# A change to a kernel

A Trainium2 kernel in raw Bass. Each change is traced through the code before it is run; then its result is given, and at the end why.

## The inputs

The reference program's inputs, by name, type and shape:

~~~text
x: float32 [2048, 128]
adj: float32 [2048, 2048]
L0_gnn_W_proj: float32 [128, 128]
L0_gnn_b_proj: float32 [128]
L0_gnn_W_gcn: float32 [128, 128]
L0_gnn_b_gcn: float32 [128]
L0_ffn_Wg: float32 [128, 8]
L0_ffn_bg: float32 [8]
L0_ffn_bias: float32 [8]
L0_ffn_W1: float32 [8, 128, 256]
L0_ffn_b1: float32 [8, 256]
L0_ffn_W2: float32 [8, 256, 128]
L0_ffn_b2: float32 [8, 128]
L1_gnn_w: float32 [128, 128]
L1_ffn_ln1_w: float32 [128]
L1_ffn_ln2_w: float32 [128]
L1_ffn_wq: float32 [128, 128]
L1_ffn_wk: float32 [64, 128]
L1_ffn_wv: float32 [64, 128]
L1_ffn_wo: float32 [128, 128]
L1_ffn_router_w: float32 [8, 128]
L1_ffn_w1: float32 [8, 341, 128]
L1_ffn_w2: float32 [8, 128, 341]
L1_ffn_w3: float32 [8, 341, 128]
~~~

## The kernel

This version passes the check below. Parts that the changes do not touch are left out, as marked.

~~~python
from contextlib import ExitStack
import concourse.bass as bass
from concourse import mybir
F32 = mybir.dt.float32
F16 = mybir.dt.float16
BF16 = mybir.dt.bfloat16
I32 = mybir.dt.int32
ALU = mybir.AluOpType
ACT = mybir.ActivationFunctionType
AX_X = mybir.AxisListType.X
P = 128
T = 2048
D = 128
NT = T // P
CW = 512
NC = T // CW
TPC = CW // P
NEG = -1e30
# ... lines 19 to 22 left out
E0 = 8
H0 = 256
K0 = H0 // P
# ... lines 26 to 30 left out
HD = 32
SX = 32.0
SW = 256.0
SH = 8.0
SQ = 8.0
STAGE = 99
class Chain:
    def __init__(self, eng, sem):
        self.eng, self.sem, self.done, self.here = eng, sem, 0, 0
        self.base = 0
    def __call__(self, ins):
        ins.then_inc(self.sem, 1)
        self.here += 1
        self.eng.wait_ge(self.sem, self.base + self.here)
    def turn(self, i, per):
        if self.here:
            self.done += self.here
            self.here = 0
        self.base = i * per + self.done
    def turn_ends(self, per):
        assert self.here == per, (self.here, per)
        self.here = 0
    def loop_ends(self, turns, per):
        self.done += turns * per
        self.base = self.done
def program(nc, x_in, adj_t, adj_in, w_proj, b_proj, w_gcn, b_gcn, f0_wg, f0_bg, f0_bias, f0_w1, f0_b1,
            f0_w2, f0_b2, g1_w, ln1, ln2, wq, wk, wv, wo, w_router, f1_w1, f1_w2, f1_w3, cos_t, sin_t, out):
    with ExitStack() as ctx:
        def sb(name, shape, dt=F32):
            return ctx.enter_context(nc.sbuf_tensor(name, shape, dt))
        def sem(name):
            return ctx.enter_context(nc.semaphore(name))
        A = sb("A", [P, NT, T])
        x = sb("x", [P, NT, D])
        xn = sb("xn", [P, NT, D])
        G = sb("G", [P, NT, D])
        R = sb("R", [P, 5 * T])
        xT = sb("xT", [P, T])
        ident = sb("ident", [P, P])
        ones = sb("ones", [P, 32])
        ones_b = sb("ones_b", [P, 32], BF16)
        neg_half = sb("neg_half", [P, NT])
        rev = sb("rev", [P, NT, 8])
        wmat = sb("wmat", [P, 3, P])
        cols = sb("cols", [P, 8])
        wg32 = sb("wg32", [P, 8])
        wg16 = sb("wg16", [P, 2, 8], F16)
        gbias = sb("gbias", [P, 2, 8])
        b2_sb = sb("b2_sb", [8, D])
        bst = sb("bst", [P, NT, 6])
        mv = sb("mv", [P, NT, 2])
        ve = sb("ve", [P, NT])
        rstd = sb("rstd", [P, NT])
        rd = sb("rd", [P, NT])
        dis = sb("dis", [P, NT])
        lg = xT[:, 0:10 * NT * 8].rearrange("p (n t e) -> p n t e", n=10, e=8)
# ... lines 87 to 92 stand in the diff
        mbuf = R[:, FB * T:(FB + 1) * T].bitcast(BF16).rearrange("p (b t) -> p b t", b=2)
        h2T = R[:, 4 * T:5 * T]
        asum = h2T
        a_row, f_row, e_row, c_row = (R[:, n * T:(n + 1) * T] for n in range(4))
        rT = xT[:, 0:2 * CW].rearrange("p (b t) -> p b t", b=2)
        gen = xT[:, 2 * CW:2 * CW + 8]
        thr, bit, cand, ge = (gen[:, n:n + 1].bitcast(I32) for n in range(4))
# ... lines 100 to 118 stand in the diff
        hagg = R[:, 0:2 * CW].rearrange("p (b t) -> p b t", b=2)
        zs = R[:, 2 * CW:4 * CW].rearrange("p (b t) -> p b t", b=2)
        ez = R[:, 4 * CW:6 * CW].rearrange("p (b t) -> p b t", b=2)
        cos_sb = R[:, 2 * T:3 * T]
        sin_sb = R[:, 3 * T:4 * T]
        o = 4 * T
        wq32, wk32, wv32, wo32, wr32 = (R[:, o + a:o + b] for a, b in ((0, 128), (128, 192), (192, 256), (256, 384), (384, 392)))
        o += 392
        watt = R[:, o:o + 456].bitcast(F16).rearrange("p (s n) -> p s n", s=2)
# ... lines 128 to 131 left out
        Qs = AF[:, 0:NH * T // 2].bitcast(F16).rearrange("p (h t) -> p h t", h=NH)
        a = NH * T // 2
# ... lines 134 to 183 left out
        lg1 = G[:, :, :].rearrange("p t d -> p (t d)")[:, 0:10 * NT * 8].rearrange("p (n t e) -> p n t e", n=10, e=8)
        th, tl = xT16[:, 0:T], xT16[:, T:2 * T]
        ps = ctx.enter_context(nc.psum_tensor("ps", [P, 8, CW], F32))
# ... lines 187 to 190 left out
        s_const = sem("constants_made")
        s_cpool = sem("pool_steps")
        s_dve = sem("vector_steps")
# ... lines 194 to 213 left out
        s_x1 = sem("gnn0_added")
        s_asum = sem("adj_tiles_summed")
        s_degc = sem("deg_columns")
        s_degv = sem("deg_plus_one")
        s_dis = sem("deg_isqrt_ready")
        s_xhi = sem("x_high_ready")
        s_xlo = sem("x_low_ready")
        s_wg = sem("gate_weights_split")
        s_gate = sem("gate_product")
        s_diff = sem("top_difference_ready")
        s_ediff = sem("exp_difference_ready")
# ... lines 225 to 230 stand in the diff
        s_hlo = sem("hidden0_low")
        s_y0 = sem("expert0_output")
        s_add0 = sem("expert0_added")
# ... lines 234 to 239 stand in the diff
        g_tanh = sem("general_filtered")
        g_row = sem("general_rows_selected")
        g_tr = sem("general_transposed")
        g_cp = sem("general_transposed_copied")
        g_feat = sem("general_features_ready")
        g_mm = sem("general_multiplied")
# ... lines 246 to 285 left out
        s_comb1 = sem("combine1_ready")
# ... lines 287 to 306 left out
        count = len(max_units(0))
        neg_done.append(count)
        for c in range(NC):
            todo = max_units(c + 1) if c + 1 < NC else []
            n = TPC * (c + 1)
            per_step = -(-len(todo) // n)
            for turn, (_, j) in enumerate([step for step in steps if step[0] == c]):
                units_at[(c, j)] = todo[turn * per_step:(turn + 1) * per_step]
                if turn == 3 and c:
# ... lines 316 to 321 stand in the diff
            (wmat[:, 2, :], g1_w), (cols[:, 1:2], b_gcn), (cols[:, 2:3], ln1), (cols[:, 3:4], ln2),
            (wg32[:, :], f0_wg), (gbias[:, 0, :], f0_bg.partition_broadcast(P)),
            (gbias[:, 1, :], f0_bias.partition_broadcast(P)), (b2_sb[:, :], f0_b2),
        ]
# ... lines 326 to 331 stand in the diff
                w = slice(TPC * g, TPC * g + TPC)
                sp.dma_start(x[:, w, :], x_in[:, w, :]).then_inc(s_x[g], 16)
            for j in range(NT):
                sp.dma_start(A[:, j, :], adj_t[j]).then_inc(s_A[j], 16)
            def load_expert0(s, e):
                sp.dma_start(st_w1[:, s, :], f0_w1[bass.ds(e, 1), :, :].rearrange("a p h -> (a p) h")).then_inc(s_ld0[s], 16)
                sp.dma_start(st_w2[:, s, :, :], f0_w2[bass.ds(e, 1), :, :, :].rearrange("a p k d -> (a p) k d")).then_inc(s_ld0[s], 16)
                sp.dma_start(st_b1[:, s, :], f0_b1[bass.ds(e, 1), :, :].rearrange("a p k -> (a p) k")).then_inc(s_ld0[s], 16)
            with many_entries(sp):
                sp.dma_start(a_row, adj_in[0]).then_inc(g_load, 16)
                with sp.Fori(1, NT) as i:
                    sp.wait_ge(g_sq, i)
                    sp.dma_start(a_row, adj_in[bass.ds(i, 1), :, :].rearrange("a p t -> (a p) t")).then_inc(g_load, 16)
                sp.wait_ge(g_mm, 4 * NT + 2)
            if STAGE >= 2:
                sp.wait_ge(s_aggp, NT)
                sp.wait_ge(s_cntp, NT)
                load_expert0(0, 0)
# ... lines 350 to 356 stand in the diff
                for dst, src in ((cos_sb, cos_t), (sin_sb, sin_t)):
                    for h in range(NH):
                        sp.dma_start(dst[HD * h:HD * h + HD, :], src).then_inc(s_attw, 16)
                for dst, src in ((wq32, wq), (wk32, wk), (wv32, wv), (wo32, wo), (wr32, w_router)):
                    sp.dma_start(dst, src).then_inc(s_attw, 16)
            def load_expert1(s, e):
                sp.dma_start(v13[:, s, 0, :], f1_w1[bass.ds(e, 1), :, :].rearrange("a p h -> (a p) h")).then_inc(s_ld1[s], 16)
                sp.dma_start(v13[:, s, 1, :], f1_w3[bass.ds(e, 1), :, :].rearrange("a p h -> (a p) h")).then_inc(s_ld1[s], 16)
                sp.dma_start(v2[:, s, 0:2, :], f1_w2[bass.ds(e, 1), 0:2 * P, :].rearrange("a (k p) d -> (a p) k d", p=P)
                             ).then_inc(s_ld1[s], 16)
                sp.dma_start(v2[0:KS1[2][1], s, 2, :], f1_w2[bass.ds(e, 1), 2 * P:H1, :].rearrange("a p d -> (a p) d")
                             ).then_inc(s_ld1[s], 16)
            if STAGE >= 4:
                for half in range(2):
                    w = slice(2 * CW * half, 2 * CW * half + 2 * CW)
                    for done, src, dst, heads, order in ((s_qlo, q16, Qs, NH, (0, 1, 0)), (s_klo, k16, Ks, NKV, (0, 0, 1))):
                        sp.wait_ge(done, 2 * half + 2)
                        for n, part in enumerate(order):
                            for h in range(heads):
                                sp.dma_start(dst[HD * n:HD * n + HD, h, w], src[HD * h:HD * h + HD, part, w]
                                             ).then_inc(s_stack[half], 16)
                load_expert1(0, 0)
                load_expert1(1, 1)
                with sp.Fori(1, E1 // 2) as i:
                    for s in range(2):
                        sp.wait_ge(s_y1, (2 * i + s - 1) * NC + 2)
                        load_expert1(s, 2 * i + s)
                for g in range(NC):
                    sp.wait_ge(s_add1, (E1 - 1) * NC + g + 1 + 2)
                    sp.dma_start(out[:, TPC * g:TPC * g + TPC, :], x[:, TPC * g:TPC * g + TPC, :]).then_inc(s_out, 16)
                sp.wait_ge(s_out, 16 * NC)
            else:
                if STAGE == 1:
                    sp.wait_ge(s_x1, NC)
                elif STAGE == 2:
                    sp.wait_ge(s_add0, E0 * NC + 2)
                else:
                    sp.wait_ge(s_x3, NC)
                sp.dma_start(out, x[:, :, :]).then_inc(s_out, 16)
                sp.wait_ge(s_out, 16)
        @block.gpsimd
        def _(pool):
# ... lines 399 to 403 left out
            pool.affine_select(out=ident[:, :], in_=ident[:, :], compare_op=ALU.not_equal, fill=1.0, base=0,
                               pattern=[[-1, P]], channel_multiplier=1).then_inc(s_const, 1)
            pool.iota(rev[:, :, :], pattern=[[0, NT], [-1, 8]], base=8, channel_multiplier=0,
                      allow_small_or_imprecise_dtypes=True).then_inc(s_const, 1)
# ... lines 408 to 414 left out
            pool.wait_ge(s_A[0], 16)
            for j in range(1, NT):
                pool.wait_ge(s_A[j], 16)
                pool.tensor_tensor(asum, A[:, 0, :] if j == 1 else asum, A[:, j, :], ALU.add).then_inc(s_asum, 1)
                pool.wait_ge(s_asum, j)
# ... lines 420 to 425 stand in the diff
                return
            pool.wait_ge(s_dis, 1)
            for g in range(NC):
                w = slice(TPC * g, TPC * g + TPC)
                pool.wait_ge(s_var, 2 * NC + g + 1)
                chain(pool.tensor_tensor(rstd[:, w], ve[:, w], neg_half[:, 0:TPC], ALU.pow))
                pool.tensor_tensor(rd[:, w], rstd[:, w], dis[:, w], ALU.mult).then_inc(s_rstd, 1)
            if STAGE < 4:
# ... lines 434 to 437 left out
            chain(pool.affine_select(out=mask_ts[:, :], in_=mask_ts[:, :], compare_op=ALU.is_ge, fill=NEG, base=0,
                                     pattern=[[-1, P]], channel_multiplier=1))
            chain(pool.affine_select(out=mask_st[:, :], in_=mask_st[:, :], compare_op=ALU.is_ge, fill=NEG, base=0,
# ... lines 441 to 459 left out
        def _(act):
# ... lines 461 to 464 left out
            act.wait_ge(s_first, 16 * len(first))
            for g in range(NC):
                act.wait_ge(s_h2p, g + 1)
                act.activation(h2T[:, CW * g:CW * g + CW], ps[:, 4 + g, :], ACT.Tanh, bias=cols[:, 0:1]).then_inc(s_h2, 1)
# ... lines 469 to 471 left out
            def features(done):
                for g in range(NC):
                    act.activation(xT[:, CW * g:CW * g + CW], ps[:, g, :], ACT.Relu, bias=cols[:, 1:2]).then_inc(done, 1)
# ... lines 475 to 477 left out
            with many_entries(act):
                with act.Fori(0, NT) as i:
                    act.wait_ge(g_sq, i + 1)
                    act.activation(f_row, f_row, ACT.Tanh).then_inc(g_tanh, 1)
                    for q in range(4):
                        act.wait_ge(g_tr, 4 * i + q + 1)
                        act.wait_ge(g_mm, 4 * i + q + 1)
                        act.activation(rT[:, q % 2, :], ps[:, 6 + q % 2, :], ACT.Copy).then_inc(g_cp, 1)
                act.wait_ge(g_mm, 4 * NT + 2)
                features(g_feat)
            def high_parts(n):
                g = n % NC
                act.wait_ge(s_tr, NC + n + 1)
                act.activation(xh[:, CW * g:CW * g + CW], ps[:, n % 2 + 6, :], ACT.Copy, scale=SX).then_inc(s_xhi, 1)
            if STAGE < 2:
# ... lines 493 to 526 stand in the diff
                act.wait_ge(s_agg1, c + 1)
                if c >= 2:
                    act.wait_ge(s_z, c - 1)
                act.activation(hagg[:, c % 2, :], ps[:, c, :], ACT.Copy).then_inc(s_hagg, 1)
            def elu_exp(c):
                act.wait_ge(s_zn, c + 1)
                act.activation(ez[:, c % 2, :], ez[:, c % 2, :], ACT.Exp).then_inc(s_ez, 1)
# ... lines 534 to 538 left out
            if STAGE < 4:
                return
            def high1(n, bank):
                g = n % NC
                act.wait_ge(s_tr1, n + 1)
                act.activation(th[:, CW * g:CW * g + CW], ps[:, bank, :], ACT.Copy, scale=SX).then_inc(s_thi, 1)
            for g in range(NC):
                high1(g, 6 + g % 2)
            for g in range(NC):
                w = slice(CW * g, CW * g + CW)
                act.wait_ge(s_qr, g + 1)
                act.activation(q16[:, 0, w], rope[:, 2, :], ACT.Copy).then_inc(s_qhi, 1)
                act.wait_ge(s_vp, g + 1)
                act.activation(V[:, TPC * g:TPC * g + TPC, :].rearrange("p t d -> p (t d)"), ps[:, 4 + g % 2, 0:TPC * NKV * HD],
                               ACT.Copy, scale=1.0 / (SX * SW)).then_inc(s_V, 1)
                act.wait_ge(s_kr, g + 1)
                act.activation(k16[:, 0, w], rope[0:NKV * HD, 5, :], ACT.Copy).then_inc(s_khi, 1)
            for n, (c, j) in enumerate(steps):
                t0 = max(0, P * (j - TPC * c))
                for pair in range(2):
# ... lines 559 to 561 left out
                    act.activation(Pb[:, n % 2, 2 * pair:2 * pair + 2, t0:CW], ps[:, 2 * pair:2 * pair + 2, t0:CW], ACT.Exp,
                                   scale=1.0 / (SQ * SQ * float(HD) ** 0.5)).then_inc(s_p, 1)
                if last_step(c, j):
                    act.wait_ge(s_pv, n + 1)
                    act.activation(o_sb, ps[:, 6, :], ACT.Copy).then_inc(s_od, 1)
# ... lines 567 to 569 left out
            act.activation(lg1[:, 2], lg1[:, 1], ACT.Exp).then_inc(s_re, 1)
            act.sem_inc(s_silu, 2)
            def silu(i, u):
# ... lines 573 to 576 left out
                act.activation(silu_sb[0:rows, u % 2, :], ps[0:rows, u % 2, :], ACT.Silu, scale=1.0 / (SX * SW)).then_inc(s_silu, 1)
            def high_hidden(i, u):
# ... lines 579 to 582 left out
                act.activation(g_hi[0:rows, gg % 2, k, :], g32[0:rows, u % 4, :], ACT.Copy).then_inc(s_ghi, 1)
# ... lines 584 to 593 left out
        def _(pe):
# ... lines 595 to 598 left out
            pe.wait_ge(s_const, 1)
# ... lines 600 to 602 left out
            pe.wait_ge(s_first, 16 * len(first))
            for g in range(NC):
                pe.wait_ge(s_pre_ev, g + 1)
                pe.matmul(ps[:, 4 + g, :], wmat[:, 0, :], xT[:, CW * g:CW * g + CW], start=True, stop=True).then_inc(s_h2p, 1)
# ... lines 607 to 626 left out
            pe.transpose(ps[0:1, 6, 0:P], cnt[:, 0:1], ident[:, :]).then_inc(s_cmT, 1)
            with many_entries(pe):
                pe.sem_inc(g_mm, 2)
# ... lines 630 to 643 left out
            for g in range(NC):
# ... lines 645 to 647 left out
                if g >= 2:
                    pe.wait_ge(s_x1, g - 1)
                for q in range(TPC):
                    t = TPC * g + q
                    last = pe.transpose(ps[:, 6 + g % 2, P * q:P * q + P], xT[:, P * t:P * t + P], ident[:, :])
                last.then_inc(s_ftr, 1)
            def degrees():
                pe.wait_ge(s_asum, NT - 1)
                for t in range(NT):
                    last = pe.matmul(ps[:, 5, t:t + 1], asum[:, P * t:P * t + P], ones[:, 0:1], start=True, stop=True)
                last.then_inc(s_degc, 1)
            if STAGE < 2:
                return
            for g in range(NC):
                pe.wait_ge(s_xn, NC + g + 1)
# ... lines 663 to 669 stand in the diff
                if t % TPC == 0:
                    pe.wait_ge(s_xlo, t // TPC + 1)
# ... lines 672 to 726 stand in the diff
                if c == 0:
                    pe.wait_ge(s_xn, 3 * NC)
                for j in range(NT):
                    if j // TPC == c:
                        q = j % TPC
                        pe.matmul(ps[:, c, P * q:P * q + P], G[:, j, :], ident[:, :], start=(j == 0), stop=False,
# ... lines 733 to 869 left out
            pe.sem_inc(s_y1, 2)
# ... lines 871 to 904 left out
        def _(dve):
# ... lines 906 to 908 left out
            def statistics(g, src):
# ... lines 910 to 915 left out
                dve.tensor_scalar(ve[:, TPC * g:TPC * g + TPC], mv[:, TPC * g:TPC * g + TPC, 1], EPS_LN, None,
                                  ALU.add).then_inc(s_var, 1)
            def normalise(n, g, src, dst):
                dve.wait_ge(s_rstd, n)
                for t in range(TPC * g, TPC * g + TPC):
                    last = dve.tensor_scalar(dst[:, t, :], src[:, t, :], mv[:, t, 0:1], rstd[:, t:t + 1], ALU.subtract, ALU.mult)
                last.then_inc(s_xn, 1)
# ... lines 923 to 927 left out
            for g in range(NC):
                dve.wait_ge(s_tr, g + 1)
                dve.tensor_copy(xT[:, CW * g:CW * g + CW], ps[:, g, :]).then_inc(s_pre_ev, 1)
# ... lines 931 to 951 left out
            dve.reduce_max(cnt[:, 0:1], ps[:, 4, :], AX_X).then_inc(s_cmax, 1)
# ... lines 953 to 955 left out
            with many_entries(dve):
# ... lines 957 to 960 left out
                with dve.Fori(0, NT) as i:
# ... lines 962 to 979 left out
                    step(dve.tensor_scalar(c_row, f_row, thr_f, 0.0, ALU.is_gt, ALU.add, accum_out=cnt_f))
                    step(dve.tensor_scalar(need_f, cnt_f, -1.0, float(TOP), ALU.mult, ALU.add))
                    step(dve.tensor_scalar(c_row, f_row, thr_f, None, ALU.is_equal))
                    dve.wait_ge(g_mm, 4 * i + 2)
                    step(dve.tensor_tensor_scan(e_row, c_row, c_row, 0.0, ALU.add, ALU.max))
                    step(dve.scalar_tensor_tensor(out=c_row, in0=e_row, scalar=need_f, in1=c_row, op0=ALU.is_le, op1=ALU.mult))
                    step(dve.scalar_tensor_tensor(out=c_row, in0=f_row, scalar=thr_f, in1=c_row, op0=ALU.is_gt, op1=ALU.add))
                    dve.tensor_tensor(e_row, f_row, c_row, ALU.mult).then_inc(g_row, 1)
                    dve.wait_ge(g_row, i + 1)
                    step.turn_ends(W)
            for g in range(NC):
                dve.wait_ge(s_ftr, g + 1)
                dve.tensor_tensor(x[:, TPC * g:TPC * g + TPC, :].rearrange("p a d -> p (a d)"), ps[:, 6 + g % 2, :],
                                  x[:, TPC * g:TPC * g + TPC, :].rearrange("p a d -> p (a d)"), ALU.add).then_inc(s_x1, 1)
# ... lines 994 to 1002 stand in the diff
                g = n % NC
                dve.wait_ge(s_xhi, n + 1)
                dve.scalar_tensor_tensor(out=xl[:, CW * g:CW * g + CW], in0=ps[:, n % 2 + 6, :], scalar=SX,
                                         in1=xh[:, CW * g:CW * g + CW], op0=ALU.mult, op1=ALU.subtract).then_inc(s_xlo, 1)
# ... lines 1007 to 1106 stand in the diff
                dve.wait_ge(s_rstd, 2 * NC + g + 1)
                for t in range(TPC * g, TPC * g + TPC):
                    last = dve.tensor_scalar(G[:, t, :], x[:, t, :], mv[:, t, 0:1], rd[:, t:t + 1], ALU.subtract, ALU.mult)
                last.then_inc(s_xn, 1)
            if STAGE >= 4:
                dve.wait_ge(s_attw, 16 * (2 * NH + 5))
                for src, ln, a, b in ((wq32, 2, WQ, WQR), (wk32, 2, WK, WKR), (wv32, 2, WV, WR), (wr32, 3, WR, WR + 8)):
                    chain(dve.tensor_scalar(src, src, cols[:, ln:ln + 1], SW, ALU.mult, ALU.mult))
                    chain(split(watt[:, 0, a:b], watt[:, 1, a:b], src, 1.0))
# ... lines 1116 to 1123 left out
            for c in range(NC):
# ... lines 1125 to 1137 left out
                dve.scalar_tensor_tensor(out=rows(x, c), in0=ez[:, c % 2, :], scalar=-1.0, in1=rows(x, c), op0=ALU.add,
                                         op1=ALU.add).then_inc(s_x3, 1)
# ... lines 1140 to 1149 left out
            def low1(n, bank):
                g = n % NC
                dve.wait_ge(s_thi, n + 1)
                dve.scalar_tensor_tensor(out=tl[:, CW * g:CW * g + CW], in0=ps[:, bank, :], scalar=SX,
                                         in1=th[:, CW * g:CW * g + CW], op0=ALU.mult, op1=ALU.subtract).then_inc(s_tlo, 1)
            for g in range(NC):
                low1(g, 6 + g % 2)
            for g in range(NC):
                w = slice(CW * g, CW * g + CW)
                for (bank, parts, b0, ready, done, hi_done, lo_done, dst) in (
# ... lines 1160 to 1165 left out
                    dve.tensor_tensor(rope[0:parts, b0 + 2, :], rope[0:parts, b0, :], rope[0:parts, b0 + 1, :],
                                      ALU.add).then_inc(done, 1)
                for (parts, b0, hi_done, lo_done, dst) in ((P, 0, s_qhi, s_qlo, q16), (NKV * HD, 3, s_khi, s_klo, k16)):
                    dve.wait_ge(hi_done, g + 1)
                    dve.tensor_tensor(dst[:, 1, w], rope[0:parts, b0 + 2, :], dst[:, 0, w], ALU.subtract).then_inc(lo_done, 1)
                dve.wait_ge(s_klo, g + 1)
            read = [0]
            def unit(what):
# ... lines 1174 to 1176 left out
                if what[0] == "max":
                    _, t, h, b = what
                    width = P * (t % TPC + 1) if b == t // TPC else CW
                    dve.reduce_max(pm[:, h, t % TPC, b:b + 1], ps[:, bank, 0:width], AX_X).then_inc(s_rmf, 1)
# ... lines 1181 to 1183 left out
                else:
                    c = what[1]
                    dve.tensor_tensor(rows(xn, c), ps[:, bank, :], rows(xn, c), ALU.add).then_inc(s_rmf, 1)
# ... lines 1187 to 1208 left out
            for g in range(NC):
# ... lines 1210 to 1217 left out
                dve.scalar_tensor_tensor(out=ve[:, w], in0=ve[:, w], scalar=EPS_RMS, in1=mv[:, w, 1], op0=ALU.add,
                                         op1=ALU.add).then_inc(s_ms, 1)
# ... lines 1220 to 1226 left out
            def split_expert1(s, count):
                dve.wait_ge(s_ld1[s], 64 * count)
# ... lines 1229 to 1232 left out
                dve.scalar_tensor_tensor(out=v2l[:, s, 0:2], in0=v2[:, s, 0:2], scalar=SW, in1=v2h[:, s, 0:2], op0=ALU.mult, op1=ALU.subtract)
                r = KS1[2][1]
                chain(dve.tensor_scalar(v2h[0:r, s, 2], v2[0:r, s, 2], SW, None, ALU.mult))
                dve.scalar_tensor_tensor(out=v2l[0:r, s, 2], in0=v2[0:r, s, 2], scalar=SW, in1=v2h[0:r, s, 2], op0=ALU.mult,
                                         op1=ALU.subtract).then_inc(s_w1, 1)
            split_expert1(0, 1)
            chain(dve.tensor_tensor(x[:, :, :].rearrange("p t d -> p (t d)"), x[:, :, :].rearrange("p t d -> p (t d)"),
                                    xn[:, :, :].rearrange("p t d -> p (t d)"), ALU.add))
            bc = lambda v: v.unsqueeze(2).broadcast_to([P, NT, 8])
            dve.wait_ge(s_rt, 1)
            chain(dve.tensor_scalar(lg1[:, 0], ps[:, 6, 0:8 * NT].rearrange("p (t e) -> p t e", e=8), 1.0 / (SX * SW), None, ALU.mult))
            chain(dve.reduce_max(sm[:, 0], lg1[:, 0], AX_X))
            dve.tensor_tensor(lg1[:, 1], lg1[:, 0], bc(sm[:, 0]), ALU.subtract).then_inc(s_rl, 1)
            dve.wait_ge(s_re, 1)
# ... lines 1247 to 1259 stand in the diff
            dve.sem_inc(s_add1, 2)
            def hidden(i, u):
                rows_ = KS1[u % 3][1]
                dve.wait_ge(s_silu, 24 * i + u + 1 + 2)
                dve.wait_ge(s_h3, 24 * i + u + 1)
                dve.wait_ge(s_glo, 24 * i + u + 1)
                dve.scalar_tensor_tensor(out=g32[0:rows_, u % 4, :], in0=ps[0:rows_, 2 + u % 2, :], scalar=SH / (SX * SW),
                                         in1=silu_sb[0:rows_, u % 2, :], op0=ALU.mult, op1=ALU.mult).then_inc(s_hh, 1)
            def low_hidden(i, u):
# ... lines 1269 to 1271 left out
                dve.tensor_tensor(g_lo[0:rows_, gg % 2, k, :], g32[0:rows_, u % 4, :], g_hi[0:rows_, gg % 2, k, :],
                                  ALU.subtract).then_inc(s_glo, 1)
# ... lines 1274 to 1299 left out
            per = 2 * 5
# ... lines 1301 to 1341 left out
~~~

## The check

Each version is built for the chip and then run in the instruction-level simulator with its race detector on. The run must end, and the outputs must be finite and agree with the reference within bounds. A version can fail by a data race, a semaphore race, a deadlock, NaN or inf, wrong values, a read of memory that it has not written, or a refusal by the build. The simulator fills memory that was never written with NaN and refuses most reads of bytes that still belong to an earlier tile.

## Change 1, to the kernel above

~~~diff
--- before.py
+++ after.py
@@ -87,6 +87,8 @@
         sm = sb("sm", [P, 12, NT])
         comb = sb("comb", [P, NT, 8])
         cnt = sb("cnt", [P, 4])
+        st_b1 = sb("st_b1", [P, 2, K0])
+        b1s = sb("b1s", [P, 2, K0])
         flag = sb("flag", [1, 1], I32)
         FB = 3
         fbuf = R[:, 0:FB * T].rearrange("p (b t) -> p b t", b=FB)
@@ -100,19 +102,17 @@
         thr_f, cand_f, cnt_f, need_f = gen[:, 0:1], gen[:, 2:3], gen[:, 4:5], gen[:, 5:6]
         st_w1 = R[:, 0:512].rearrange("p (s h) -> p s h", s=2)
         st_w2 = R[:, 512:1024].rearrange("p (s k d) -> p s k d", s=2, k=K0)
-        st_b1 = R[:, 1024:1028].rearrange("p (s k) -> p s k", s=2)
-        w1h = R[:, 1028:1284].bitcast(F16).rearrange("p (s h) -> p s h", s=2)
-        w1l = R[:, 1284:1540].bitcast(F16).rearrange("p (s h) -> p s h", s=2)
-        w2h = R[:, 1540:1796].bitcast(F16).rearrange("p (s k d) -> p s k d", s=2, k=K0)
-        w2l = R[:, 1796:2052].bitcast(F16).rearrange("p (s k d) -> p s k d", s=2, k=K0)
-        h32 = R[:, 2052:2052 + 4 * CW].rearrange("p (b t) -> p b t", b=4)
-        o = 2052 + 4 * CW
-        hh_hi = R[:, o:o + 2 * K0 * CW // 2].bitcast(F16).rearrange("p (b k t) -> p b k t", b=2, k=K0)
-        o += K0 * CW
-        hh_lo = R[:, o:o + 2 * K0 * CW // 2].bitcast(F16).rearrange("p (b k t) -> p b k t", b=2, k=K0)
-        o += K0 * CW
-        combT = R[0:8, o:o + T]
-        o += T
+        w1h = R[:, 1024:1280].bitcast(F16).rearrange("p (s h) -> p s h", s=2)
+        w1l = R[:, 1280:1536].bitcast(F16).rearrange("p (s h) -> p s h", s=2)
+        w2h = R[:, 1536:1792].bitcast(F16).rearrange("p (s k d) -> p s k d", s=2, k=K0)
+        w2l = R[:, 1792:2048].bitcast(F16).rearrange("p (s k d) -> p s k d", s=2, k=K0)
+        h32 = R[:, 2048:2048 + 4 * CW].rearrange("p (b t) -> p b t", b=4)
+        o = 2048 + 4 * CW
+        hh_hi = R[:, o:o + 4 * K0 * CW // 2].bitcast(F16).rearrange("p (b k t) -> p b k t", b=4, k=K0)
+        o += 2 * K0 * CW
+        hh_lo = R[:, o:o + 4 * K0 * CW // 2].bitcast(F16).rearrange("p (b k t) -> p b k t", b=4, k=K0)
+        o += 2 * K0 * CW
+        combT = xT[0:8, :]
         G16 = G[:, :, :].rearrange("p t d -> p (t d)").bitcast(F16)
         xh, xl = G16[:, 0:T], G16[:, T:2 * T]
         assert o <= 5 * T
@@ -225,6 +225,7 @@
         s_comb = sem("combine_weights_ready")
         s_ld0 = [sem(f"expert0_weights_slot{i}") for i in range(2)]
         s_w0 = sem("expert0_weights_split")
+        s_w00 = sem("first_expert0_weights_split")
         s_h0 = sem("hidden0_product")
         s_relu = sem("hidden0_relu")
         s_hhi = sem("hidden0_high")
@@ -234,6 +235,9 @@
         s_cT = sem("combine_transposed")
         s_cTc = sem("combine_transposed_copied")
         s_b2 = sem("bias2_product")
+        s_b2a = sem("bias2_added")
+        s_b1s = sem("first_bias_scaled")
+        s_logit = sem("gate_logits_ready")
         s_out = sem("output_stored")
         g_load = sem("general_rows_loaded")
         g_sq = sem("general_squares")
@@ -316,6 +320,7 @@
                     units_at[(c, j)] = units_at[(c, j)] + [("out", c - 1)]
                 count += len(units_at[(c, j)])
             neg_done.append(count)
+        H_BANKS = (0, 1, 6, 7)
         block = ctx.enter_context(nc.Block())
         first = [(wmat[:, 0, :], w_proj), (wmat[:, 1, :], w_gcn), (cols[:, 0:1], b_proj)]
         small = [
@@ -326,6 +331,22 @@
         def many_entries(eng):
             eng.wait_ge(s_flag, 1)
             return eng.If(eng.value_load(flag[0:1, 0:1], min_val=0, max_val=1) > 0)
+        def pick(chain, dve, n, L, lg):
+            eq, key, km = lg[:, 1], lg[:, 2], sm[:, 5]
+            value, hot = sm[:, n], lg[:, 3 + n]
+            bc = lambda v: v.unsqueeze(2).broadcast_to([P, NT, 8])
+            chain(dve.reduce_max(value, L, AX_X))
+            chain(dve.tensor_tensor(eq, L, bc(value), ALU.is_equal))
+            chain(dve.tensor_tensor(key, eq, rev[:, :, :], ALU.mult))
+            chain(dve.reduce_max(km, key, AX_X))
+            chain(dve.tensor_tensor(hot, key, bc(km), ALU.is_equal))
+            if n == 0:
+                chain(dve.scalar_tensor_tensor(out=lg[:, 5], in0=hot, scalar=NEG, in1=L, op0=ALU.mult, op1=ALU.add))
+        def combine_weights(chain, eng, w1, w2, lg):
+            bc = lambda v: v.unsqueeze(2).broadcast_to([P, NT, 8])
+            chain(eng.tensor_tensor(lg[:, 6], lg[:, 3], bc(w1), ALU.mult))
+            chain(eng.tensor_tensor(lg[:, 7], lg[:, 4], bc(w2), ALU.mult))
+            return eng.tensor_tensor(comb[:, :, :], lg[:, 6], lg[:, 7], ALU.add)
         @block.sync
         def _(sp):
             for g in range(NC):
@@ -350,7 +371,7 @@
                 load_expert0(1, 1)
                 with sp.Fori(1, E0 // 2) as i:
                     for s in range(2):
-                        sp.wait_ge(s_y0, (2 * i + s - 1) * NC + 2)
+                        sp.wait_ge(s_y0, (2 * i + s - 1) * NC + 4)
                         load_expert0(s, 2 * i + s)
             if STAGE >= 3:
                 sp.wait_ge(s_add0, E0 * NC + 2)
@@ -420,6 +441,24 @@
             if STAGE >= 2:
                 for g in range(NC):
                     inverse_root(NC + g + 1, g)
+            if STAGE < 2:
+                return
+            def split_expert0(s, count):
+                pool.wait_ge(s_ld0[s], 48 * count)
+                pool.tensor_scalar(b1s[:, s, :], st_b1[:, s, :], SH, None, ALU.mult)
+                pool.tensor_scalar(st_w2[:, s], st_w2[:, s], SW, None, ALU.mult)
+                chain(pool.tensor_scalar(st_w1[:, s], st_w1[:, s], SW, None, ALU.mult))
+                pool.tensor_copy(w2h[:, s], st_w2[:, s])
+                chain(pool.tensor_copy(w1h[:, s], st_w1[:, s]))
+                pool.tensor_tensor(w2l[:, s], st_w2[:, s], w2h[:, s], ALU.subtract)
+                pool.tensor_tensor(w1l[:, s], st_w1[:, s], w1h[:, s], ALU.subtract).then_inc(s_w0, 1)
+            split_expert0(1, 1)
+            with pool.Fori(1, E0 // 2) as i:
+                chain.turn(i - 1, 4)
+                for s in range(2):
+                    split_expert0(s, i + 1)
+                chain.turn_ends(4)
+            chain.loop_ends(E0 // 2 - 1, 4)
             pool.wait_ge(s_degv, 1)
             pool.tensor_tensor(dis[:, :], sm[:, 11, :], neg_half[:, :], ALU.pow).then_inc(s_dis, 1)
             if STAGE < 3:
@@ -493,34 +532,34 @@
                 return
             for g in range(NC):
                 high_parts(g)
-            act.wait_ge(s_diff, 1)
-            act.activation(sm[:, 3, :], sm[:, 2, :], ACT.Exp).then_inc(s_ediff, 1)
-            act.sem_inc(s_relu, 2)
-            def relu(i, u):
-                s, g, k = u // (NC * K0), u // K0 % NC, u % K0
+            act.sem_inc(s_relu, 4)
+            def relu(i, gg, k):
+                s, u = gg // NC, gg * K0 + k
                 act.wait_ge(s_h0, 8 * K0 * i + u + 1)
                 act.wait_ge(s_hlo, 8 * K0 * i + u + 1)
-                act.activation(h32[:, u % 4, :], ps[:, u % 2, :], ACT.Relu, bias=st_b1[:, s, k:k + 1],
-                               scale=1.0 / (SX * SW)).then_inc(s_relu, 1)
-            def high(i, u):
-                g, k = u // K0, u % K0
-                act.wait_ge(s_relu, 8 * K0 * i + u + 1 + 2)
-                act.wait_ge(s_y0, 8 * i + g + 1)
-                act.activation(hh_hi[:, g % 2, k, :], h32[:, u % 4, :], ACT.Copy, scale=SH).then_inc(s_hhi, 1)
-            def turn(i):
-                relu(i, 0)
-                for u in range(1, 8 * K0):
-                    relu(i, u)
-                    high(i, u - 1)
-                    if isinstance(i, int) and u == 3 * K0:
-                        bias2_copy()
-                high(i, 8 * K0 - 1)
-            def bias2_copy():
-                act.wait_ge(s_cT, 1)
-                act.activation(combT[:, :], ps[0:8, 4:8, :], ACT.Copy).then_inc(s_cTc, 1)
-            with act.Fori(0, E0 // 2 - 1) as i:
-                turn(i)
-            turn(E0 // 2 - 1)
+                act.wait_ge(s_y0, 8 * i + gg + 1)
+                act.activation(h32[:, u % 4, :], ps[:, H_BANKS[u % 4], :], ACT.Relu, bias=st_b1[:, s, k:k + 1],
+                               scale=1.0 / (SX * SW))
+                act.activation(hh_hi[:, gg % 4, k, :], ps[:, H_BANKS[u % 4], :], ACT.Relu, bias=b1s[:, s, k:k + 1],
+                               scale=SH / (SX * SW)).then_inc(s_relu, 1)
+            def bias2_copy(half):
+                act.wait_ge(s_cT, half + 1)
+                act.activation(combT[:, 2 * CW * half:2 * CW * half + 2 * CW], ps[0:8, 4:6, :], ACT.Copy).then_inc(s_cTc, 1)
+            act.wait_ge(s_b1s, 1)
+            for gg in range(2 * NC):
+                if gg == NC:
+                    act.wait_ge(s_w0, 1)
+                for k in range(K0):
+                    relu(0, gg, k)
+                if gg == 1:
+                    act.wait_ge(s_diff, 1)
+                    act.activation(sm[:, 3, :], sm[:, 2, :], ACT.Exp).then_inc(s_ediff, 1)
+                if gg in (4, 5):
+                    bias2_copy(gg - 4)
+            with act.Fori(1, E0 // 2) as i:
+                for gg in range(2 * NC):
+                    for k in range(K0):
+                        relu(i, gg, k)
             if STAGE < 3:
                 return
             def aggregate_copy(c):
@@ -663,7 +702,7 @@
                 if g >= 2:
                     pe.wait_ge(s_xlo, g - 1)
                 else:
-                    pe.wait_ge(s_x1, NC)
+                    pe.wait_ge(s_x1, NC - 1 + g)
                 transpose_rows(g, 6 + g % 2)
             pe.wait_ge(s_wg, 1)
             for t in range(NT):
@@ -672,55 +711,67 @@
                 for n, (a, b) in enumerate(((xh, 0), (xl, 0), (xh, 1))):
                     last = pe.matmul(ps[:, 4, 8 * t:8 * t + 8], a[:, P * t:P * t + P], wg16[:, b, :], start=(n == 0), stop=(n == 2))
             last.then_inc(s_gate, 1)
-            degrees()
-            pe.sem_inc(s_y0, 2)
+            pe.sem_inc(s_y0, 4)
             def hidden(i, gg):
                 s, g = gg // NC, gg % NC
                 if g == 0:
-                    pe.wait_ge(s_w0, 2 * i + s + 1)
+                    if isinstance(i, int) and gg == 0:
+                        pe.wait_ge(s_w00, 1)
+                    else:
+                        pe.wait_ge(s_w0, 2 * i + s)
                 for k in range(K0):
                     u = gg * K0 + k
                     pe.wait_ge(s_relu, 8 * K0 * i + u + 1)
                     for n, (w, a) in enumerate(((w1h, xh), (w1h, xl), (w1l, xh))):
-                        last = pe.matmul(ps[:, u % 2, :], w[:, s, P * k:P * k + P], a[:, CW * g:CW * g + CW],
+                        last = pe.matmul(ps[:, H_BANKS[u % 4], :], w[:, s, P * k:P * k + P], a[:, CW * g:CW * g + CW],
                                          start=(n == 0), stop=(n == 2))
                     last.then_inc(s_h0, 1)
             def output(i, gg):
-                s = gg // NC
+                s = gg // NC % 2
                 pe.wait_ge(s_hlo, 8 * K0 * i + (gg + 1) * K0 + 4)
                 pe.wait_ge(s_add0, 8 * i + gg + 1)
                 for q in range(TPC):
                     n = 0
                     for k in range(K0):
                         for a, w in ((hh_hi, w2h), (hh_hi, w2l), (hh_lo, w2h)):
-                            last = pe.matmul(ps[:, 2 + gg % 2, P * q:P * q + P], a[:, gg % 2, k, P * q:P * q + P],
+                            last = pe.matmul(ps[:, 2 + gg % 2, P * q:P * q + P], a[:, gg % 4, k, P * q:P * q + P],
                                              w[:, s, k, :], start=(n == 0), stop=(n == 3 * K0 - 1))
                             n += 1
                 last.then_inc(s_y0, 1)
-            def bias2_transpose():
+            def bias2_transpose(half):
                 pe.wait_ge(s_comb, 1)
-                for t in range(NT):
-                    last = pe.transpose(ps[0:8, 4 + t // TPC, P * (t % TPC):P * (t % TPC) + P], comb[:, t, :], ident[:, :])
+                pe.wait_ge(s_degv, 1)
+                if half:
+                    pe.wait_ge(s_cTc, 1)
+                for t in range(2 * TPC):
+                    last = pe.transpose(ps[0:8, 4 + t // TPC, P * (t % TPC):P * (t % TPC) + P], comb[:, 2 * TPC * half + t, :],
+                                        ident[:, :])
                 last.then_inc(s_cT, 1)
-            def bias2_product():
-                pe.wait_ge(s_cTc, 1)
-                for t in range(NT):
-                    last = pe.matmul(ps[:, 4 + t // TPC, P * (t % TPC):P * (t % TPC) + P], combT[:, P * t:P * t + P],
+            def bias2_product(half):
+                pe.wait_ge(s_cTc, 2)
+                if half:
+                    pe.wait_ge(s_b2a, 1)
+                for t in range(2 * TPC):
+                    tt = 2 * TPC * half + t
+                    last = pe.matmul(ps[:, 4 + t // TPC, P * (t % TPC):P * (t % TPC) + P], combT[:, P * tt:P * tt + P],
                                      b2_sb[:, :], start=True, stop=True)
                 last.then_inc(s_b2, 1)
-            def turn(i):
+            for gg in range(2 * NC):
+                hidden(0, gg)
+                if gg >= 2:
+                    output(0, gg - 2)
+                if gg == 1:
+                    degrees()
+                if gg in (4, 5):
+                    bias2_transpose(gg - 4)
+                if gg in (6, 7):
+                    bias2_product(gg - 6)
+            with pe.Fori(1, E0 // 2) as i:
                 for gg in range(2 * NC):
                     hidden(i, gg)
-                    if gg:
-                        output(i, gg - 1)
-                    if isinstance(i, int) and gg == 2:
-                        bias2_transpose()
-                    if isinstance(i, int) and gg == 3:
-                        bias2_product()
-                output(i, 2 * NC - 1)
-            with pe.Fori(0, E0 // 2 - 1) as i:
-                turn(i)
-            turn(E0 // 2 - 1)
+                    output(i, gg - 2)
+            for gg in (2 * NC - 2, 2 * NC - 1):
+                output(E0 // 2 - 1, gg)
             if STAGE < 3:
                 return
             def aggregate(c):
@@ -994,9 +1045,10 @@
                 if STAGE >= 2:
                     dve.wait_ge(s_x1, g + 1)
                     statistics(g, x)
+                    if g:
+                        normalise(NC + g, g - 1, x, xn)
             if STAGE >= 2:
-                for g in range(NC):
-                    normalise(NC + g + 1, g, x, xn)
+                normalise(2 * NC, NC - 1, x, xn)
             if STAGE < 2:
                 return
             def low_parts(n):
@@ -1007,100 +1059,88 @@
             def split(hi, lo, src, scale):
                 chain(dve.tensor_scalar(hi, src, scale, None, ALU.mult))
                 return dve.scalar_tensor_tensor(out=lo, in0=src, scalar=scale, in1=hi, op0=ALU.mult, op1=ALU.subtract)
-            def split_expert0(s, count):
-                dve.wait_ge(s_ld0[s], 48 * count)
-                split(w2h[:, s], w2l[:, s], st_w2[:, s], SW)
-                split(w1h[:, s], w1l[:, s], st_w1[:, s], SW).then_inc(s_w0, 1)
             dve.wait_ge(s_small, 16 * len(small))
             split(wg16[:, 0, :], wg16[:, 1, :], wg32[:, :], SW).then_inc(s_wg, 1)
             for g in range(NC):
                 low_parts(g)
-            split_expert0(0, 1)
-            def top2(L, lg):
-                eq, key, m, km = lg[:, 1], lg[:, 2], sm[:, 4], sm[:, 5]
-                bc = lambda v: v.unsqueeze(2).broadcast_to([P, NT, 8])
-                for n, (value, hot) in enumerate(((sm[:, 0], lg[:, 3]), (sm[:, 1], lg[:, 4]))):
-                    chain(dve.reduce_max(value, L, AX_X))
-                    chain(dve.tensor_tensor(eq, L, bc(value), ALU.is_equal))
-                    chain(dve.tensor_tensor(key, eq, rev[:, :, :], ALU.mult))
-                    chain(dve.reduce_max(km, key, AX_X))
-                    chain(dve.tensor_tensor(hot, key, bc(km), ALU.is_equal))
-                    if n == 0:
-                        chain(dve.scalar_tensor_tensor(out=lg[:, 5], in0=hot, scalar=NEG, in1=L, op0=ALU.mult, op1=ALU.add))
-                        L = lg[:, 5]
-            def combine_weights(w1, w2, lg):
-                bc = lambda v: v.unsqueeze(2).broadcast_to([P, NT, 8])
-                chain(dve.tensor_tensor(lg[:, 6], lg[:, 3], bc(w1), ALU.mult))
-                chain(dve.tensor_tensor(lg[:, 7], lg[:, 4], bc(w2), ALU.mult))
-                return dve.tensor_tensor(comb[:, :, :], lg[:, 6], lg[:, 7], ALU.add)
-            dve.wait_ge(s_const, 2)
+            dve.wait_ge(s_ld0[0], 48)
+            dve.tensor_scalar(b1s[:, 0, :], st_b1[:, 0, :], SH, None, ALU.mult).then_inc(s_b1s, 1)
+            split(w1h[:, 0], w1l[:, 0], st_w1[:, 0], SW)
+            split(w2h[:, 0], w2l[:, 0], st_w2[:, 0], SW).then_inc(s_w00, 1)
             dve.wait_ge(s_gate, 1)
             chain(dve.tensor_tensor(lg[:, 8, 0, :], gbias[:, 0, :], gbias[:, 1, :], ALU.add))
-            chain(dve.scalar_tensor_tensor(out=lg[:, 0], in0=ps[:, 4, 0:8 * NT].rearrange("p (t e) -> p t e", e=8),
-                                           scalar=1.0 / (SX * SW),
-                                           in1=lg[:, 8, 0, :].unsqueeze(1).broadcast_to([P, NT, 8]), op0=ALU.mult, op1=ALU.add))
-            top2(lg[:, 0], lg)
-            dve.tensor_tensor(sm[:, 2], sm[:, 1], sm[:, 0], ALU.subtract).then_inc(s_diff, 1)
-            dve.wait_ge(s_ediff, 1)
-            chain(dve.tensor_scalar(sm[:, 6], sm[:, 3], 1.0, None, ALU.add))
-            chain(dve.reciprocal(sm[:, 7], sm[:, 6]))
-            chain(dve.tensor_tensor(sm[:, 8], sm[:, 3], sm[:, 7], ALU.mult))
-            combine_weights(sm[:, 7], sm[:, 8], lg).then_inc(s_comb, 1)
-            dve.wait_ge(s_comb, 1)
-            dve.wait_ge(s_degc, 1)
-            dve.tensor_scalar(sm[:, 11, :], ps[:, 5, 0:NT], 1.0, None, ALU.add).then_inc(s_degv, 1)
+            dve.scalar_tensor_tensor(out=lg[:, 0], in0=ps[:, 4, 0:8 * NT].rearrange("p (t e) -> p t e", e=8),
+                                     scalar=1.0 / (SX * SW), in1=lg[:, 8, 0, :].unsqueeze(1).broadcast_to([P, NT, 8]),
+                                     op0=ALU.mult, op1=ALU.add).then_inc(s_logit, 1)
+            dve.wait_ge(s_const, 2)
+            dve.wait_ge(s_logit, 1)
+            pick(chain, dve, 0, lg[:, 0], lg)
             dve.sem_inc(s_hlo, 4)
             dve.sem_inc(s_add0, 2)
-            def low(i, u):
-                g, k = u // K0, u % K0
-                dve.wait_ge(s_hhi, 8 * K0 * i + u + 1)
-                dve.scalar_tensor_tensor(out=hh_lo[:, g % 2, k, :], in0=h32[:, u % 4, :], scalar=SH,
-                                         in1=hh_hi[:, g % 2, k, :], op0=ALU.mult, op1=ALU.subtract).then_inc(s_hlo, 1)
+            def low(i, gg):
+                for k in range(K0):
+                    u = gg * K0 + k
+                    dve.wait_ge(s_relu, 8 * K0 * i + u + 1 + 4)
+                    dve.wait_ge(s_y0, 8 * i + gg + 1)
+                    dve.scalar_tensor_tensor(out=hh_lo[:, gg % 4, k, :], in0=h32[:, u % 4, :], scalar=SH,
+                                             in1=hh_hi[:, gg % 4, k, :], op0=ALU.mult, op1=ALU.subtract).then_inc(s_hlo, 1)
+            wcol = sm[:, 9:11, :]
+            def weight_column(i, s):
+                chain(dve.tensor_scalar(wcol[:, s, :], comb[:, :, bass.ds(2 * i + s, 1)].rearrange("p t a -> p (t a)"),
+                                        1.0 / (SH * SW), None, ALU.mult))
             def add(i, gg):
-                s, g = gg // NC, gg % NC
-                dve.wait_ge(s_y0, 8 * i + gg + 1 + 2)
-                if gg:
+                s, g = gg // NC % 2, gg % NC
+                dve.wait_ge(s_y0, 8 * i + gg + 1 + 4)
+                if not (isinstance(i, int) and 8 * i + gg == 0):
                     dve.wait_ge(s_add0, 8 * i + gg + 2)
                 for q in range(TPC):
                     t = TPC * g + q
                     last = dve.scalar_tensor_tensor(out=x[:, t, :], in0=ps[:, 2 + gg % 2, P * q:P * q + P],
                                                     scalar=wcol[:, s, t:t + 1], in1=x[:, t, :], op0=ALU.mult, op1=ALU.add)
                 last.then_inc(s_add0, 1)
-            wcol = sm[:, 9:11, :]
-            def turn(i, last):
-                for s in range(2):
-                    chain(dve.tensor_scalar(wcol[:, s, :], comb[:, :, bass.ds(2 * i + s, 1)].rearrange("p t a -> p (t a)"),
-                                            1.0 / (SH * SW), None, ALU.mult))
-                    for g in range(NC):
-                        gg = NC * s + g
-                        for k in range(K0):
-                            low(i, gg * K0 + k)
-                        if gg:
-                            add(i, gg - 1)
-                            if last and gg > NC:
-                                statistics_of_gnn1(gg - 1 - NC)
-                        if last and gg == 4:
-                            dve.wait_ge(s_b2, 1)
-                            dve.wait_ge(s_add0, 8 * i + gg + 2)
-                            dve.tensor_tensor(x[:, :, :].rearrange("p t d -> p (t d)"), ps[:, 4:8, :].rearrange("p c t -> p (c t)"),
-                                              x[:, :, :].rearrange("p t d -> p (t d)"), ALU.add).then_inc(s_x1, 1)
-                            dve.wait_ge(s_x1, NC + 1)
-                        if g == 1 and not (last and s == 1):
-                            split_expert0(1 - s, i + 1 + s)
-                add(i, 2 * NC - 1)
-                if last:
-                    statistics_of_gnn1(NC - 1)
             def statistics_of_gnn1(g):
                 if STAGE >= 3:
                     dve.wait_ge(s_add0, (E0 - 1) * NC + g + 1 + 2)
                     statistics(g, x)
-            per = 2 * 3
-            with dve.Fori(0, E0 // 2 - 1) as i:
-                chain.turn(i, per)
-                turn(i, False)
-                chain.turn_ends(per)
-            chain.loop_ends(E0 // 2 - 1, per)
-            turn(E0 // 2 - 1, True)
+            def turn(i, first, last):
+                for gg in range(2 * NC):
+                    low(i, gg)
+                    if first and gg == 0:
+                        pick(chain, dve, 1, lg[:, 5], lg)
+                        dve.tensor_tensor(sm[:, 2], sm[:, 1], sm[:, 0], ALU.subtract).then_inc(s_diff, 1)
+                    if first and gg == 1:
+                        dve.wait_ge(s_ediff, 1)
+                        chain(dve.tensor_scalar(sm[:, 6], sm[:, 3], 1.0, None, ALU.add))
+                        chain(dve.reciprocal(sm[:, 7], sm[:, 6]))
+                        chain(dve.tensor_tensor(sm[:, 8], sm[:, 3], sm[:, 7], ALU.mult))
+                        combine_weights(chain, dve, sm[:, 7], sm[:, 8], lg).then_inc(s_comb, 1)
+                        dve.wait_ge(s_comb, 1)
+                        dve.wait_ge(s_degc, 1)
+                        dve.tensor_scalar(sm[:, 11, :], ps[:, 5, 0:NT], 1.0, None, ALU.add).then_inc(s_degv, 1)
+                    if gg in (2, 6):
+                        weight_column(i, gg // NC)
+                    if not first or gg >= 2:
+                        add(i, gg - 2)
+                    if last and gg >= NC + 2:
+                        statistics_of_gnn1(gg - 2 - NC)
+                    if first and gg in (6, 7):
+                        half = gg - 6
+                        w = slice(2 * TPC * half, 2 * TPC * half + 2 * TPC)
+                        dve.wait_ge(s_b2, half + 1)
+                        dve.wait_ge(s_add0, gg - 1 + 2)
+                        dve.tensor_tensor(x[:, w, :].rearrange("p t d -> p (t d)"), ps[:, 4:6, :].rearrange("p c t -> p (c t)"),
+                                          x[:, w, :].rearrange("p t d -> p (t d)"), ALU.add).then_inc(s_b2a, 1)
+                        dve.wait_ge(s_b2a, half + 1)
+            turn(0, True, False)
+            with dve.Fori(1, E0 // 2 - 1) as i:
+                chain.turn(i - 1, 2)
+                turn(i, False, False)
+                chain.turn_ends(2)
+            chain.loop_ends(E0 // 2 - 2, 2)
+            turn(E0 // 2 - 1, False, True)
+            for gg in (2 * NC - 2, 2 * NC - 1):
+                add(E0 // 2 - 1, gg)
+                statistics_of_gnn1(gg - NC)
             if STAGE < 3:
                 return
             for g in range(NC):
@@ -1247,13 +1287,14 @@
             chain(dve.reduce_sum(sm[:, 6], lg1[:, 2], AX_X))
             chain(dve.reciprocal(sm[:, 7], sm[:, 6]))
             chain(dve.tensor_tensor(lg1[:, 0], lg1[:, 2], bc(sm[:, 7]), ALU.mult))
-            top2(lg1[:, 0], lg1)
+            pick(chain, dve, 0, lg1[:, 0], lg1)
+            pick(chain, dve, 1, lg1[:, 5], lg1)
             chain(dve.tensor_tensor(sm[:, 2], sm[:, 0], sm[:, 1], ALU.add))
             chain(dve.tensor_scalar(sm[:, 2], sm[:, 2], 1e-9, None, ALU.add))
             chain(dve.reciprocal(sm[:, 3], sm[:, 2]))
             chain(dve.tensor_tensor(sm[:, 6], sm[:, 0], sm[:, 3], ALU.mult))
             chain(dve.tensor_tensor(sm[:, 7], sm[:, 1], sm[:, 3], ALU.mult))
-            combine_weights(sm[:, 6], sm[:, 7], lg1).then_inc(s_comb1, 1)
+            combine_weights(chain, dve, sm[:, 6], sm[:, 7], lg1).then_inc(s_comb1, 1)
             dve.wait_ge(s_comb1, 1)
             dve.sem_inc(s_hh, 2)
             dve.sem_inc(s_glo, 4)
~~~

### Trace

1. Hunks in order.
- SBUF: `st_b1` leaves `R`; new `b1s` [P,2,2].
- `R`: w1h..w2l at 1024:2048, `h32` 2048:4096, `hh_hi` and `hh_lo` four slots each (4096:6144, 6144:8192); `combT` = `xT[0:8, :]`.
- New semaphores `s_w00`, `s_b2a`, `s_b1s`, `s_logit`; `H_BANKS = (0, 1, 6, 7)`.
- `pick` and `combine_weights` hoisted.
- SP: reload wait on `s_y0` goes from +2 to +4.
- Pool: takes `split_expert0` for experts 1 to 7.
- ACT: `relu` writes `h32` and `hh_hi` from PSUM; `bias2_copy` in halves from banks 4:6.
- PE: `s_x1` wait, seed 4 on `s_y0`, `output` lags two groups, bias2 in halves, `degrees()` moved.
- DVE: `normalise` interleaved, expert 0 split, `low`, `add`, `weight_column` reordered.
- Layer 1: `top2` becomes two `pick` calls.

2. Space. The final `o` is 8192, below 5*T = 10240. `asum` at 8192:10240 is not overlapped. The new SBUF tensors add 32 bytes a partition before padding; the full total cannot be formed, since lines are left out.

3. Who writes `b1s[:, 0]` first, and is ACT's read ordered? DVE does `wait_ge(s_ld0[0], 48)`, then `tensor_scalar(b1s[:, 0, :], ...).then_inc(s_b1s, 1)`; ACT does `act.wait_ge(s_b1s, 1)`. Closed. In `split(w1h[:, 0], ...)` the hi write is chained; the lo write carries no increment, but the later chained instruction and `then_inc(s_w00, 1)` follow it on the same FIFO queue, and PE waits `s_w00`.

4. Pool counts. `split_expert0(1, 1)` makes two chain calls; `turn(i - 1, 4)` moves them into `done`; each trip makes 2×2 = 4. `s_w0` reaches 1 for expert 1, then 2..7 for experts 2..7. PE waits `2*i + s`: expert 1 needs 1, expert 2 needs 2, expert 7 needs 7. The counts agree. `s_ld0[s]` at 48*(i+1): expert 2 is the second load of slot 0, 96. Agrees. Inside the Pool split, the in-place scales are followed by a chain wait before the copies, and the copies by a chain wait before the subtracts; all operands are SBUF and each core keeps its partitions.

5. Can Pool overwrite slot s while it is still in use? SP reloads expert e = 2i+s after `s_y0 >= (e-1)*4 + 4`. For e = 2 that is 8: seed 4 plus the four outputs of expert 0. Those outputs wait `s_hlo`, which waits `s_relu`, so `st_b1`, `b1s`, w1h and w2h of expert 0 are all consumed. For e = 7: 28, outputs through expert 5. Output 23 is issued in trip 3 at gg = 1, ahead of `hidden(3, 4)`, which needs expert 7. For e = 2: output 3 is issued in turn 0 at gg = 5. No cycle here.

6. Hidden banks. PE `wait_ge(s_relu, 16*i + u + 1)` with seed 4 means relu U-4 is done before bank `H_BANKS[u % 4]` is rewritten. For U = 2, 3 (banks 6, 7), the last readers are `high_parts` and `low_parts`; PE waited `s_xlo` up to 4 in the gate loop. Closed. In `relu` the first activation has no increment; the second, later in ACT's FIFO, increments `s_relu`, and `low` waits `U + 1 + 4`. `h32[u % 4]` reuse: `s_hlo >= U+1` with seed 4 means low U-4 done. `hh_hi[gg % 4]`: `s_y0 >= G+1` means output G-4 done.

7. Negative gg in `output(i, gg - 2)`. For gg = -2: `s = -2 // 4 % 2 = 1`, slot `-2 % 4 = 2`, bank 2, global group 8i-2, whose slot is 6 % 4 = 2. Its wait is 16i + 2, the seed plus lows through group 8i-2. `add(i, -2)` gives s = 1, g = 2, and reads `wcol[:, 1]`, which is rewritten only at gg = 6; `wcol[:, 0]` is written at gg = 2, before `add(i, 0)`. The scalars match the experts.

8. Deadlock in turn 0? DVE at gg = 1 waits `s_ediff` (ACT after relu of gg 1, needing `s_diff` from DVE gg 0) and `s_degc` (PE after `hidden(0, 1)`). `degrees` waits `s_asum`, earlier in Pool's program. `bias2_transpose` waits `s_comb` and `s_degv`, both from DVE gg = 1. `bias2_product(1)` waits `s_b2a >= 1`; DVE gg = 6 needs `s_b2 >= 1` (PE at gg 6) and `s_add0 >= 7`, reached by `add(0, 4)`: seed 2 plus 5. Pool's `s_degv` wait comes after its loop and is long met. All waits can be met.

9. Banks 4 and 5. DVE reads bank 4 for the logits, and bank 5 for `s_degv`; the transposes wait `s_comb` and `s_degv`. Half 1 waits `s_cTc >= 1`; the product waits `s_cTc >= 2`, and half 1 waits `s_b2a`. Ordered. `combT` overlaps `lg` in `xT[:, 0:1280]`; ACT's copy waits `s_cT`, which follows `s_comb`, the last use of `lg` in this layer.

10. `pe.wait_ge(s_x1, NC - 1 + g)`: bank 6 was last read by the add of g = 2 (`s_x1` = 3), bank 7 by g = 3 (4). Both waits match. The interleaved `normalise(NC + g, g - 1, ...)` waits `s_rstd` for a group whose statistics were issued one trip earlier.

11. Bias add on `x`. At gg = 6 the instruction writes tiles 0:8 after `s_add0 >= 7`, then waits `s_b2a`. At gg = 7, `add(0, 5)` waits 7 and follows that `s_b2a` wait; the second half writes tiles 8:16 after `s_add0 >= 8`. `add(1, -2)` follows the wait for 2. Each tile receives the bias once.

12. Same-engine rewrite without a wait. `weight_column(i, 0)` at gg = 2 writes `wcol[:, 0]`, last read by `add(i-1, 3)`; later adds waited `s_add0` past it. `wcol[:, 1]` at gg = 6 was last read by `add(i, -1)`; `add(i, 0)` waited past it. `low` writes `hh_lo[gg % 4]` after `s_y0 >= G+1`. DVE chain count is 2 a trip, with two loop trips and `loop_ends(2, 2)`.

13. Is any semaphore wait met by two kinds of increment? The seeds: `act.sem_inc(s_relu, 4)` now follows `high_parts` directly; PE's first wait `s_relu >= 1` can only be met by it, since relu 0 needs `s_h0`. `dve.sem_inc(s_hlo, 4)` follows the chained `pick`. SP's wait `s_y0 >= 8` counts one PE queue. For `s_ld0[0]`, the reload to 96 is issued after `s_y0 >= 8`, behind DVE's wait for 48. `s_w0`: ACT waits only for 1; in later trips `b1s` reaches ACT through PE's `s_w0` wait and `s_h0`. The Pool write of `b1s` has no increment of its own, but the chained instruction after it and the `s_w0` increment follow in per-core FIFO order.

14. Values. `hh_hi` = Relu(ps·SH/(SX·SW) + SH·b1) = 8·h, and `low` subtracts it from 8·`h32`, so rounding is absorbed. Pool scales in place by 256, exact in fp32, then casts and subtracts. Removed `s_x1` increment to NC+1: no printed wait exceeds NC; SP lines 350 to 356 wait `s_add0`.

15. Weighing. No fault certain on every schedule was found. The riskiest new accesses are ACT's write of `combT` over `lg`, closed by `act.wait_ge(s_cT, half + 1)` behind `pe.wait_ge(s_comb, 1)`, and Pool's overwrite of the weight slots, closed by `sp.wait_ge(s_y0, (2 * i + s - 1) * NC + 4)`. A race report on instructions without their own increment remains the most likely failure. The forecast is a pass.

Verdict before the run: it passes the check (chance of passing: 62 in 100).

### Result

The version passed the check.

## Why change 1 passed

A near version failed with a data race:

~~~text
RaceCondition: Single-core race (core 0)
READ(R) without proper synchronization with prior op WRITE(R) which is DVE instruction #159, but this READ is only synchronized with DVE instructions through #157.
Prior Instruction I-5531 : DVE TensorScalarPtr out=[dt.float16@R_set+2048:[[20480, 128], [1, 256]]] in=[dt.float32@R_set:[[10240, 128], [1, 256]], 256] op0=AluOpType.mult reverse0=False op1=AluOpType.bypass reverse1=False apply_transpose=False is_tensor_scalar_addr=False is_scalar_tensor_tensor=False is_tensor_tensor_scan=False negate_second_output=False  update:S[vector_steps]++1
[cut]
~~~

From that version to this one:

~~~diff
--- before.py
+++ after.py
@@ -226,4 +226,5 @@
         s_ld0 = [sem(f"expert0_weights_slot{i}") for i in range(2)]
         s_w0 = sem("expert0_weights_split")
+        s_w00 = sem("first_expert0_weights_split")
         s_h0 = sem("hidden0_product")
         s_relu = sem("hidden0_relu")
@@ -715,5 +716,8 @@
                 s, g = gg // NC, gg % NC
                 if g == 0:
-                    pe.wait_ge(s_w0, 2 * i + s + 1)
+                    if isinstance(i, int) and gg == 0:
+                        pe.wait_ge(s_w00, 1)
+                    else:
+                        pe.wait_ge(s_w0, 2 * i + s)
                 for k in range(K0):
                     u = gg * K0 + k
@@ -1063,5 +1067,5 @@
             dve.tensor_scalar(b1s[:, 0, :], st_b1[:, 0, :], SH, None, ALU.mult).then_inc(s_b1s, 1)
             split(w1h[:, 0], w1l[:, 0], st_w1[:, 0], SW)
-            split(w2h[:, 0], w2l[:, 0], st_w2[:, 0], SW).then_inc(s_w0, 1)
+            split(w2h[:, 0], w2l[:, 0], st_w2[:, 0], SW).then_inc(s_w00, 1)
             dve.wait_ge(s_gate, 1)
             chain(dve.tensor_tensor(lg[:, 8, 0, :], gbias[:, 0, :], gbias[:, 1, :], ALU.add))
~~~

The weakest place is the hand-over of expert 0's weights to PE, now that two engines do the splits. The rule comes from the code: where each split adds 1, a count below the total identifies a finished split only if the increments come in a known order, as when one engine's compute instructions increment that semaphore in program order.

In the near version DVE's split of expert 0 and Pool's `split_expert0(1, 1)` both incremented `s_w0`. Pool waits there only for `s_ld0[1]`, so its increment alone could meet `pe.wait_ge(s_w0, 2 * i + s + 1)`, which is 1 for the first group.

The message fits. I-5531 writes 256 float16 at `R_set+2048`, fp32 column 1024, which is `w1h[:, 0]`, from `st_w1[:, 0]` times 256. It is DVE #159, and the reader is synchronized only through #157. Two DVE instructions earlier in the code stands the last `low_parts`, whose `s_xlo` PE waits for in the gate loop. The reader's name is cut; it is likely the first matmul of `hidden(0, 0)`.

This version closes the race with `.then_inc(s_w00, 1)` and `pe.wait_ge(s_w00, 1)`. Only Pool increments `s_w0`, to 1 through 7 for experts 1 through 7, matching `2 * i + s`. The original kernel was safe with the same `+ 1` wait because DVE alone incremented `s_w0`. On a chip: not run.

The trace in hindsight. Steps 3 and 4 decided it: PE waits on `s_w00` for DVE's split, and `s_w0` counts Pool's splits 1 to 7. Step 13 asked which waits two kinds of increment can meet but did not say that `s_w00` keeps DVE off `s_w0`, and step 15 ranked other accesses as riskiest. Step 4 (Pool's earlier chain calls) and step 10 (`statistics`, `inverse_root`) rested partly on left-out lines. Step 2 could not form the SBUF total, and step 6 did not trace the earlier readers of banks 0 and 1. The pass settles those for the build and simulator, along with step 15's doubt about instructions without their own increment.

To carry over. When part of a producer's work moves to a second engine, list every engine that increments each semaphore and check that each wait value can be reached only by the increment that follows the data it guards.
